# A change to a kernel

A Trainium2 kernel in Tile. Each change is traced through the code before it is run; then its result is given, and at the end why.

## The kernel

This version passes the check below.

~~~python
from contextlib import ExitStack
import numpy as np
import concourse.bass as bass
import concourse.tile as tile
from concourse import mybir
from concourse._compat import with_exitstack
F32 = mybir.dt.float32
AF = mybir.ActivationFunctionType
ALU = mybir.AluOpType
AX = mybir.AxisListType
PSUM = bass.MemoryType.PSUM
DRAM = bass.MemoryType.DRAM
P = 128
C = 128
H = 128
W = 128
HW = H * W
CD = 64
HD = 8
MID = 4
L = 8
G = 16
DI = 32
DS = 16
KC = 4
NG = 4
LP = 4
NH = 2
BN_EPS = 1e-5
GN_EPS = 1e-5
NRM_EPS = 1e-6
KEEP = 1.0e30
NF = W // 2 + 1
def _fields(widths):
    at, out = 0, {}
    for name, n in widths:
        out[name] = (at, n)
        at += n
    return out, at
C0, C0_N = _fields([
    ("ident", P), ("fwd", P), ("cos", P), ("sin", P), ("nsin", P), ("inv", P),
    ("eighth", P), ("mask", P), ("nmask", P),
])
C1, C1_N = _fields([
    ("ident", P), ("spread", LP * P), ("gather", LP * DI), ("taps", KC * L), ("same4", LP),
    ("group", P), ("ends", 2 * DI), ("place", NH * P),
])
W0, W0_N = _fields([
    ("bn1_g", 1), ("bn1_b", 1), ("bn1_m", 1), ("bn1_v", 1), ("tau", 1),
    ("cg1_w", 2 * MID), ("cg1_b", MID), ("cgbn_g", MID), ("cgbn_b", MID), ("cgbn_m", MID),
    ("cgbn_v", MID), ("cg2_w", CD * MID), ("cg2_b", CD), ("conv_w", 9 * CD),
])
W1, W1_N = _fields([
    ("conv_b", 1), ("gn_w", 1), ("gn_b", 1), ("conv1d_b", 1), ("dt_b", 1), ("D", 1), ("xp_dt", 1),
    ("in_w", 2 * DI), ("conv1d_w", KC * DI), ("dt_w", DI), ("xp_b", DS), ("xp_c", DS),
    ("A_log", P), ("out_w", G), ("conv_w", 9 * C),
])
def _constants():
    i = np.arange(P)
    c0 = np.zeros((P, C0_N), np.float64)
    def put(c, fields, name, v):
        at, n = fields[name]
        c[:, at:at + n] = np.asarray(v, np.float64).reshape(P, n)
    ang = 2.0 * np.pi * ((i[:, None] * i[None, :]) % P) / P
    cos, sin = np.cos(ang), np.sin(ang)
    re, im = np.arange(NF), np.arange(1, NF - 1)
    sin[:, [0, NF - 1]] = 0.0
    sin[[0, NF - 1], :] = 0.0
    put(c0, C0, "ident", np.eye(P))
    put(c0, C0, "fwd", np.concatenate([cos[:, re], -sin[:, im]], 1))
    put(c0, C0, "cos", cos)
    put(c0, C0, "sin", sin)
    put(c0, C0, "nsin", -sin)
    twice = np.where((re == 0) | (re == NF - 1), 1.0, 2.0)
    put(c0, C0, "inv", np.concatenate([cos[re] * twice[:, None], 2.0 * sin[im]], 0) / HW)
    head = (i[:, None] // HD == i[None, :] // HD).astype(np.float64)
    put(c0, C0, "eighth", head / HD)
    put(c0, C0, "mask", head)
    put(c0, C0, "nmask", (head - 1.0) * KEEP)
    c1 = np.zeros((P, C1_N), np.float64)
    put(c1, C1, "ident", np.eye(P))
    k, col = i % DI, np.arange(P) % 8
    put(c1, C1, "spread", np.stack([k[:, None] == col[None, :] * LP + l for l in range(LP)], 1))
    put(c1, C1, "gather", np.stack(
        [(i % 8)[:, None] * LP + l == np.arange(DI)[None, :] for l in range(LP)], 1))
    tok = i // G
    put(c1, C1, "taps", np.stack(
        [tok[:, None] - np.arange(L)[None, :] + KC - 1 == k for k in range(KC)], 1))
    put(c1, C1, "same4", (i % LP)[:, None] == np.arange(LP)[None, :])
    item = np.where(i // DI < LP - 1, i // DI, LP)
    put(c1, C1, "ends", np.stack([
        (i % 2 == q)[:, None] & (item[:, None] == np.arange(DI)[None, :] % LP) for q in range(2)], 1))
    put(c1, C1, "place", np.stack([
        (i[:, None] // LP == i[None, :] // LP) & (np.array(to)[i % LP][:, None] == i[None, :] % LP)
        for to in ((0, LP, LP, LP), (LP, LP - 2, LP - 1, LP - 1))], 1))
    put(c1, C1, "group", (i[:, None] // 32 == i[None, :] // 32) / 32.0)
    return c0.astype(np.float32), c1.astype(np.float32)
def _taps(dil):
    t = [(ky, kx) for ky in range(3) for kx in range(3)]
    t.remove((1, 1))
    return [(ky * 3 + kx, (ky - 1) * dil, (kx - 1) * dil) for ky, kx in [(1, 1)] + t]
def _conv_taps(nc, outs, wt, srcs, base, r, dil, k0=0, k1=9):
    taps = _taps(dil)
    for n in range(k0, k1):
        t, dy, dx = taps[n]
        a, b = max(0, -(r + dy)), min(4, H - (r + dy))
        wa, wb = max(0, -dx), min(W, W - dx)
        for out, src in zip(outs, srcs):
            nc.tensor.matmul(
                out[:, a:b, wa:wb], wt[:, t, :],
                src[:, r + dy + a - base:r + dy + b - base, wa + dx:wb + dx],
                start=(n == 0), stop=(n == len(taps) - 1),
            )
@with_exitstack
def layer0(ctx, tc, x, w0, c0, x1):
    nc = tc.nc
    B = x.shape[0]
    const = ctx.enter_context(tc.tile_pool(name="l0_const", bufs=1))
    big = ctx.enter_context(tc.tile_pool(name="l0_big", bufs=1))
    ct = const.tile([P, C0_N], F32, name="l0_ct")
    wt = const.tile([P, W0_N], F32, name="l0_wt")
    nc.scalar.dma_start(wt, w0)
    nc.scalar.dma_start(ct, c0)
    def cf(name):
        at, n = C0[name]
        return ct[:, at:at + n]
    def wf(name):
        at, n = W0[name]
        return wt[:, at:at + n]
    convw = wf("conv_w").rearrange("p (t c) -> p t c", c=CD)
    def bn(g, v, m, beta, extra, n, name):
        s = const.tile([P, n], F32, name=f"{name}_s")
        t = const.tile([P, n], F32, name=f"{name}_t")
        nc.vector.tensor_scalar(s, v, BN_EPS, None, ALU.add)
        nc.scalar.activation(s, s, AF.Sqrt)
        nc.vector.reciprocal(s, s)
        nc.vector.tensor_mul(s, s, g)
        if extra is None:
            nc.vector.tensor_mul(t, m, s)
            nc.vector.tensor_sub(t, beta, t)
        else:
            nc.vector.tensor_sub(t, extra, m)
            nc.vector.tensor_mul(t, t, s)
            nc.vector.tensor_add(t, t, beta)
        return s, t
    bs, bt = bn(wf("bn1_g"), wf("bn1_v"), wf("bn1_m"), wf("bn1_b"), None, 1, "bn1")
    gs, gt = bn(wf("cgbn_g"), wf("cgbn_v"), wf("cgbn_m"), wf("cgbn_b"), wf("cg1_b"), MID, "cgbn")
    w2, b2 = wf("cg2_w"), wf("cg2_b")
    w2r = w2.rearrange("p (c m) -> p c m", m=MID)
    tau_hw = const.tile([P, 1], F32, name="tau_hw")
    nc.vector.tensor_scalar(tau_hw, wf("tau"), float(HW), None, ALU.mult)
    CH = 16
    feat = big.tile([P, H, W], F32, name="feat")
    fT = big.tile([P, P, H], F32, name="fT")
    mT = big.tile([P, H, 2 * MID], F32, name="mT")
    pT = big.tile([P, P], F32, name="pT")
    RW = 6
    NW = H // RW
    RX = RW + 6
    NP = 2 * CD // 4
    START = 3
    def first_rows():
        return [feat[:, H - (2 - b) * RX:H - (1 - b) * RX, :] for b in range(2)]
    def first_load(p):
        for b, xt in enumerate(first_rows()):
            nc.vector.memset(xt[:, 0:3, :], 0.0)
            nc.sync.dma_start(xt[:, 3:RX, :], x[2 * p + b, :, 0:RX - 3, :])
    w_mid = const.tile([P, 2, 3, CD], F32, name="w_mid")
    w_sum = const.tile([P, 3, CD], F32, name="w_sum")
    nc.vector.tensor_add(w_sum, convw[:, 0:3, :], convw[:, 6:9, :])
    nc.vector.tensor_scalar(w_sum, w_sum, 0.5, None, ALU.mult)
    for k, half in ((0, 0.5), (1, -0.5)):
        nc.vector.scalar_tensor_tensor(w_mid[:, k], convw[:, 3:6, :], half, w_sum, ALU.mult, ALU.add)
    w_four = (convw[:, 0:3, :], w_mid[:, 0], w_mid[:, 1], convw[:, 6:9, :])
    w_hid = const.tile([P, 32], F32, name="w_hid")
    nc.vector.memset(w_hid, 0.0)
    nc.vector.tensor_copy(w_hid[:, 0:2 * MID], wf("cg1_w"))
    def convolve(p):
        with tc.tile_pool(name="l0_x", bufs=2) as xp, \
                tc.tile_pool(name="l0_v", bufs=1) as vp, \
                tc.tile_pool(name="l0_t", bufs=2) as tp, \
                tc.tile_pool(name="l0_pc", bufs=1, space=PSUM) as pc, \
                tc.tile_pool(name="l0_pt", bufs=2, space=PSUM) as pt, \
                tc.tile_pool(name="l0_pm", bufs=1, space=PSUM) as pm:
            xins, vs, waiting, rowwise = {}, {}, [], {}
            FOUR = (1, 2, 0, 3)
            def load(g):
                if g == 0:
                    xins[0] = first_rows()
                    return
                lo = g * RW - 3
                n = min(RX, H - lo)
                xins[g] = []
                for b in range(2):
                    xt = xp.tile([P, RX, W], F32, name=f"xin{b}")
                    nc.sync.dma_start(xt[:, :n, :], x[2 * p + b, :, lo:lo + n, :])
                    if g < NW and n < RX:
                        nc.gpsimd.memset(xt[:, n:RX, :], 0.0)
                    xins[g].append(xt)
            def combine(g):
                for j in FOUR:
                    for b in range(2):
                        xt = xins[g][b]
                        v = vs[b, j] = vp.tile([P, 3, W], F32, name=f"v{b}{j}")
                        r0, r1, r2, r3 = (xt[:, 3 * k:3 * k + 3, :] for k in range(4))
                        eng = nc.vector if g == 0 and b == 0 else nc.gpsimd
                        if j == 1:
                            eng.tensor_add(v, r1, r2)
                        else:
                            eng.tensor_sub(v, *{0: (r0, r2), 2: (r2, r1), 3: (r1, r3)}[j])
            def columns_of(kx):
                dx = (kx - 1) * 3
                return max(0, -dx), min(W, W - dx), dx
            def block(g):
                m = {}
                for j in FOUR:
                    m[j] = pc.tile([P, 3, W], F32, name=f"m{j}")
                    for kx in (1, 0, 2):
                        wa, wb, dx = columns_of(kx)
                        for b in range(2):
                            nc.tensor.matmul(
                                m[j][b * CD:(b + 1) * CD, :, wa:wb], w_four[j][:, kx, :],
                                vs[b, j][:, :, wa + dx:wb + dx], start=(kx == 1), stop=(kx == 2))
                r = g * RW
                both = vp.tile([P, 2, 3, W], F32, name="both")
                low = vp.tile([P, 3, W], F32, name="low")
                nc.scalar.copy(low, m[2])
                nc.vector.tensor_add(both[:, 0], m[1], low)
                nc.vector.tensor_sub(both[:, 1], m[1], low)
                nc.vector.tensor_add(feat[:, r:r + 3, :], m[0], both[:, 0])
                nc.vector.tensor_sub(feat[:, r + 3:r + RW, :], both[:, 1], m[3])
                f = feat[:, r:r + RW, :]
                nc.scalar.activation(f, f, AF.Gelu, bias=bt, scale=bs)
            def rest():
                r, xt = NW * RW, xins[NW]
                m = pc.tile([P, 3, W], F32, name="m0")
                for ky in (1, 0):
                    for kx in (1, 0, 2):
                        wa, wb, dx = columns_of(kx)
                        for b in range(2):
                            nc.tensor.matmul(
                                m[b * CD:(b + 1) * CD, 0:H - r, wa:wb], convw[:, ky * 3 + kx, :],
                                xt[b][:, 3 * ky:3 * ky + H - r, wa + dx:wb + dx],
                                start=(ky == 1 and kx == 1), stop=(ky == 0 and kx == 2))
                nc.scalar.activation(feat[:, r:H, :], m[:, 0:H - r, :], AF.Gelu, bias=bt, scale=bs)
            def turn(r):
                tps = pt.tile([P, 4, P], F32, name="tps")
                for j in range(4):
                    nc.tensor.transpose(tps[:, j, :], feat[:, r + j, :], cf("ident"))
                nc.vector.tensor_copy(fT[:, :, r:r + 4], tps.rearrange("p j c -> p c j"))
                rowwise[r] = tp.tile([P, 4, P], F32, name="ft4")
                nc.scalar.copy(rowwise[r], tps)
                hidden_back()
                if r % CH + 4 == CH:
                    hidden_inputs(r + 4 - CH)
            def hidden_inputs(r0):
                mps = pm.tile([P, 4, W], F32, name="mps")
                for q in range(4):
                    nc.tensor.matmul(
                        mps[32 * q:32 * q + 32], w_hid, feat[:, r0 + 4 * q:r0 + 4 * q + 4, :],
                        start=True, stop=True)
                ms = vp.tile([P, 4, W], F32, name="ms")
                nc.scalar.copy(ms, mps)
                waiting.append((r0, ms))
            def hidden_back():
                while waiting:
                    r0, ms = waiting.pop()
                    tps = pt.tile([P, 4, P], F32, name="tps")
                    for j in range(4):
                        nc.tensor.transpose(tps[:, j, :], ms[:, j, :], cf("ident"))
                    nc.vector.tensor_copy(
                        mT[:, r0:r0 + CH, :].rearrange("p (q j) m -> p j q m", j=4),
                        tps.rearrange("p j (q k) -> p j q k", q=4)[:, :, :, 0:2 * MID])
            def products(r):
                f = rowwise.pop(r)
                for j in range(4):
                    nc.tensor.matmul(gram, f[:, j, :], f[:, j, :], start=(r + j == 0), stop=(r + j == H - 1))
            for g in range(3):
                load(g)
            combine(0)
            turned = summed = 0
            for g in range(NW + 2):
                ready = min(H, g * RW)
                if g < NW:
                    block(g)
                elif g == NW:
                    rest()
                if g + 1 < NW:
                    combine(g + 1)
                if g + 3 <= NW:
                    load(g + 3)
                while summed < turned:
                    products(summed)
                    summed += 4
                while turned + 4 <= ready:
                    turn(turned)
                    turned += 4
            hidden_back()
            while summed < turned:
                products(summed)
                summed += 4
    def spectral(p):
        with tc.tile_pool(name="l0_f1", bufs=1) as f1, \
                tc.tile_pool(name="l0_f2", bufs=2) as f2, \
                tc.tile_pool(name="l0_f3", bufs=3) as f3, \
                tc.tile_pool(name="l0_p1", bufs=1, space=PSUM) as p1:
            mid = slice(1, NF - 1)
            hid = f1.tile([P, 2, MID, NF], F32, name="hid")
            gm = f1.tile([P, P], F32, name="gm")
            dg = f1.tile([P, P], F32, name="dg")
            rn = f1.tile([P, 1], F32, name="rn")
            mx = f1.tile([P, 1], F32, name="mx")
            fas, cgs, zs, xgs, mix = {}, {}, {}, {}, {}
            def rows(key, src, j0):
                ps = p1.tile([P, 4, P], F32, name="ps")
                for k in range(4):
                    nc.tensor.matmul(
                        ps[:, k], src[:, j0 + k] if src is fT else src[:, :, j0 + k], cf("fwd"),
                        start=True, stop=True)
                fas[key] = f2.tile([P, 4, P], F32, name="fa")
                nc.scalar.copy(fas[key], ps)
            def columns(key, which):
                a, out = fas.pop(key), []
                for name, of_re, of_im in (("er", "cos", "sin"), ("ei", "nsin", "cos"))[:which]:
                    e = p1.tile([P, 4, NF], F32, name=name)
                    nc.tensor.matmul(
                        e, cf(of_re), a[:, :, 0:NF], start=True, stop=False, skip_group_check=True)
                    nc.tensor.matmul(
                        e[:, :, mid], cf(of_im), a[:, :, NF:P], start=False, stop=True,
                        skip_group_check=True)
                    out.append(e)
                return out
            def hidden(b):
                er, = columns(("m", b), 1)
                for m in range(MID):
                    nc.scalar.activation(
                        hid[:, b, m, :], er[:, m, :], AF.Gelu, bias=gt[:, m:m + 1], scale=gs[:, m:m + 1])
            def place(n):
                return n * 4 // CD, n * 4 % CD
            def gate_begin(n):
                b, c = place(n)
                cgs[n] = f3.tile([P, 4, NF], F32, name="cg")
                for i in range(4):
                    k = (c + i) * MID
                    nc.scalar.activation(
                        cgs[n][:, i, :], hid[:, b, 0, :], AF.Identity, bias=b2[:, c + i:c + i + 1],
                        scale=w2[:, k:k + 1])
            def gate_end(n):
                b, c = place(n)
                eng = nc.vector if n == 0 else nc.gpsimd
                for m in range(1, MID):
                    t = f2.tile([P, 4, NF], F32, name="cgt")
                    eng.tensor_mul(
                        t, hid[:, b, m:m + 1, :].broadcast_to([P, 4, NF]),
                        w2r[:, c:c + 4, m:m + 1].broadcast_to([P, 4, NF]))
                    eng.tensor_add(cgs[n], cgs[n], t)
            def gate_close(n):
                nc.scalar.activation(cgs[n], cgs[n], AF.Sigmoid)
            def gated(n, e):
                er, ei = e
                cg = cgs.pop(n)
                gp = f1.tile([P, 2, 4, P], F32, name="gp")
                nc.vector.tensor_mul(gp[:, 0, :, 0:NF], er, cg)
                nc.vector.tensor_mul(gp[:, 1, :, NF:P], er[:, :, mid], cg[:, :, mid])
                nc.vector.tensor_mul(gp[:, 1, :, 0:NF], ei, cg)
                nc.vector.scalar_tensor_tensor(
                    gp[:, 0, :, NF:P], ei[:, :, mid], -1.0, cg[:, :, mid], ALU.mult, ALU.mult)
                return gp
            def columns_back(n, gp):
                zps = p1.tile([P, 4, P], F32, name="zps")
                for i in range(4):
                    nc.tensor.matmul(zps[:, i, :], gp[:, 0, i, :], cf("cos"), start=True, stop=False)
                    nc.tensor.matmul(zps[:, i, :], gp[:, 1, i, :], cf("nsin"), start=False, stop=True)
                zs[n] = f2.tile([P, 4, P], F32, name="z")
                nc.vector.tensor_copy(zs[n], zps)
            def rows_back(n):
                (b, c), z = place(n), zs.pop(n)
                ops = p1.tile([P, 4, W], F32, name="ops")
                for i in range(4):
                    nc.tensor.matmul(ops[:, i, :], z[:, i, :], cf("inv"), start=True, stop=True)
                og, xg = f2.tile([P, 4, W], F32, name="og"), xgs.pop(n)
                nc.scalar.activation(ops, ops, AF.Abs)
                nc.vector.tensor_add(og, ops, xg)
                nc.sync.dma_start(
                    x1[2 * p + b][CD + c:CD + c + 4, :, :].rearrange("c h w -> h c w"), og)
            def load_gate(n):
                if n < NP:
                    b, c = place(n)
                    xgs[n] = f3.tile([P, 4, W], F32, name="xg")
                    nc.sync.dma_start(
                        xgs[n], x[2 * p + b, CD + c:CD + c + 4, :, :].rearrange("c h w -> h c w"))
            order = [r0 + j for r0 in range(H - CH, -1, -CH) for j in range(0, CH, 4)]
            def load_mixture(r0):
                mix[r0] = f2.tile([P, CH, W], F32, name="xr")
                for b in range(2):
                    nc.sync.dma_start(
                        mix[r0][b * CD:(b + 1) * CD], x[2 * p + b, 0:CD, r0:r0 + CH, :])
            def mixture():
                if not order:
                    return
                r = order.pop(0)
                r0 = r // CH * CH
                pf = p1.tile([P, 2, 4, W], F32, name="pf")
                nc.tensor.matmul(pf[:, 0], pT, feat[:, r:r + 4, :], start=True, stop=True)
                nc.tensor.matmul(pf[:, 1], cf("eighth"), feat[:, r:r + 4, :], start=True, stop=True)
                sq = f2.tile([P, 4, W], F32, name="sq")
                nc.scalar.activation(sq, pf[:, 0], AF.Square)
                nc.scalar.activation(pf[:, 1], pf[:, 1], AF.Square)
                nc.vector.tensor_add(feat[:, r:r + 4, :], pf[:, 1], sq)
                if r + 4 == r0 + CH:
                    done.append(r0)
            done = []
            def roots():
                while done:
                    r0 = done.pop(0)
                    f = feat[:, r0:r0 + CH, :]
                    nc.scalar.activation(f, f, AF.Sqrt)
                    nc.gpsimd.tensor_add(f, f, mix.pop(r0))
                    for b in range(2):
                        nc.sync.dma_start(x1[2 * p + b][0:CD, r0:r0 + CH, :], f[b * CD:(b + 1) * CD])
                    if r0 >= 2 * CH:
                        load_mixture(r0 - 2 * CH)
            def softmax(k):
                if k == 0:
                    nc.vector.tensor_copy(gm, gram)
                    nc.vector.tensor_mul(dg, gm, cf("ident"))
                    nc.vector.tensor_reduce(rn, dg, AX.X, ALU.add)
                    nc.vector.tensor_scalar(rn, rn, float(HW), NRM_EPS, ALU.mult, ALU.add)
                    nc.scalar.activation(rn, rn, AF.Sqrt)
                    nc.vector.reciprocal(rn, rn)
                    nc.vector.tensor_scalar(gm, gm, rn, None, ALU.mult)
                elif k == 1:
                    t = p1.tile([P, 2, 4, W], F32, name="pf")
                    nc.tensor.transpose(t[:, 0, 0, :], gm, cf("ident"))
                    nc.vector.tensor_scalar(gm, t[:, 0, 0, :], rn, tau_hw, ALU.mult, ALU.mult)
                    nc.vector.tensor_mul(gm, gm, cf("mask"))
                    nc.vector.tensor_add(gm, gm, cf("nmask"))
                    nc.vector.tensor_reduce(mx, gm, AX.X, ALU.max)
                    nc.vector.tensor_scalar(gm, gm, mx, None, ALU.subtract)
                    nc.scalar.activation(gm, gm, AF.Exp)
                elif k == 2:
                    nc.vector.tensor_reduce(rn, gm, AX.X, ALU.add)
                    nc.vector.reciprocal(rn, rn)
                    nc.vector.tensor_scalar(gm, gm, rn, None, ALU.mult)
                    t = p1.tile([P, 2, 4, W], F32, name="pf")
                    nc.tensor.transpose(t[:, 0, 0, :], gm, cf("ident"))
                    nc.vector.tensor_copy(pT, t[:, 0, 0, :])
            for n in range(3):
                load_gate(n)
            rows(("m", 0), mT, 0)
            hidden(0)
            rows(("m", 1), mT, MID)
            gate_begin(0)
            rows(0, fT, 0)
            hidden(1)
            gate_end(0)
            gate_close(0)
            load_mixture(H - CH)
            load_mixture(H - 2 * CH)
            for n in range(NP + 1):
                if n < NP:
                    e = columns(n, 2)
                    gp = gated(n, e)
                    for k in (1, 2) if n == 0 else (n + 2,):
                        if k < NP:
                            gate_begin(k)
                            gate_end(k)
                    if n + 1 < NP:
                        b, c = place(n + 1)
                        rows(n + 1, fT, b * CD + c)
                if n > 0:
                    rows_back(n - 1)
                if n == NP:
                    break
                if n >= START:
                    mixture()
                else:
                    softmax(n)
                columns_back(n, gp)
                if n + 1 < NP:
                    gate_close(n + 1)
                if n >= START and n % 2 == 0:
                    mixture()
                roots()
                load_gate(n + 3)
                if n == NP - 5 and 2 * p + 2 < B:
                    first_load(p + 1)
            assert not order
    p_g = ctx.enter_context(tc.tile_pool(name="l0_pg", bufs=1, space=PSUM))
    gram = p_g.tile([P, P], F32, name="gram")
    E = mybir.EngineType
    with tc.manual_schedule(engines={E.PE, E.Activation, E.DVE, E.Pool, E.SP}):
        first_load(0)
        for p in range(B // 2):
            convolve(p)
            spectral(p)
@with_exitstack
def layer1(ctx, tc, x1, w1, c1, out):
    nc = tc.nc
    B = len(x1)
    const = ctx.enter_context(tc.tile_pool(name="l1_const", bufs=1))
    dram = ctx.enter_context(tc.tile_pool(name="l1_dram", bufs=2, space=DRAM))
    ct = const.tile([P, C1_N], F32, name="l1_ct")
    wt = const.tile([P, W1_N], F32, name="l1_wt")
    nc.scalar.dma_start(wt, w1)
    nc.scalar.dma_start(ct, c1)
    def cf(name):
        at, n = C1[name]
        return ct[:, at:at + n]
    def wf(name):
        at, n = W1[name]
        return wt[:, at:at + n]
    convw = wf("conv_w").rearrange("p (t c) -> p t c", c=C)
    same4 = cf("same4")
    gather = cf("gather").rearrange("p (l d) -> p l d", d=DI)
    ends = cf("ends").rearrange("p (q d) -> p q d", d=DI)
    place = cf("place").rearrange("p (h c) -> p h c", c=P)
    m_u = cf("spread").rearrange("p (l c) -> p l c", c=P)
    m_x = const.tile([P, NH, DI, LP], F32, name="m_x")
    m_z = const.tile([P, NH, DI, LP], F32, name="m_z")
    m_dt = const.tile([P, DI, LP], F32, name="m_dt")
    m_o = const.tile([P, NH, LP, G], F32, name="m_o")
    m_bc = const.tile([P, 2, LP, DS], F32, name="m_bc")
    m_d = const.tile([P, P], F32, name="m_d")
    m_a = const.tile([P, LP, P], F32, name="m_a")
    a_exp = const.tile([P, P], F32, name="a_exp")
    in_x, in_z = wf("in_w")[:, 0:DI], wf("in_w")[:, DI:2 * DI]
    taps = cf("taps").rearrange("p (k l) -> p k l", l=L)
    w_k = wf("conv1d_w").rearrange("p (k d) -> p k d", d=DI)
    with tc.tile_pool(name="l1_prep", bufs=2) as prep:
        for k in range(KC):
            wk = prep.tile([P, DI], F32, name="wk")
            nc.vector.tensor_mul(wk, w_k[:, k, :], in_x)
            for l in range(L):
                tap = taps[:, k, l:l + 1]
                mx = m_x[:, l // LP, :, l % LP]
                if k == 0:
                    nc.vector.tensor_scalar(mx, wk, tap, None, ALU.mult)
                else:
                    nc.vector.scalar_tensor_tensor(mx, wk, tap, mx, ALU.mult, ALU.add)
        for l in range(L):
            nc.vector.tensor_scalar(
                m_z[:, l // LP, :, l % LP], in_z, taps[:, KC - 1, l:l + 1], None, ALU.mult)
        for l in range(LP):
            nc.vector.tensor_scalar(
                m_dt[:, :, l], wf("dt_w"), wf("xp_dt"), same4[:, l:l + 1], ALU.mult, ALU.mult)
            nc.vector.tensor_scalar(m_bc[:, 0, l, :], wf("xp_b"), same4[:, l:l + 1], None, ALU.mult)
            nc.vector.tensor_scalar(m_bc[:, 1, l, :], wf("xp_c"), same4[:, l:l + 1], None, ALU.mult)
        for hf in range(NH):
            for l in range(LP):
                nc.vector.tensor_scalar(m_o[:, hf, l, :], wf("out_w"), same4[:, l:l + 1], None, ALU.mult)
        nc.vector.tensor_scalar(m_d, cf("ident"), wf("D"), None, ALU.mult)
        nc.scalar.activation(a_exp, wf("A_log"), AF.Exp)
        for l in range(LP):
            nc.vector.scalar_tensor_tensor(m_a[:, l, :], a_exp, -1.0, m_u[:, l, :], ALU.mult, ALU.mult)
    m_xh = m_x.rearrange("p f d l -> p f (d l)")
    m_zh = m_z.rearrange("p f d l -> p f (d l)")
    m_dtf = m_dt.rearrange("p d l -> p (d l)")
    m_bcf = m_bc.rearrange("p b l n -> p b (l n)")
    m_of = m_o.rearrange("p f l g -> p f (l g)")
    CH = 8
    RB = 4
    N = RB * C
    GP = 2
    wk1 = ctx.enter_context(tc.tile_pool(name="l1_w1", bufs=1))
    wk2 = ctx.enter_context(tc.tile_pool(name="l1_w2", bufs=2))
    wk3 = ctx.enter_context(tc.tile_pool(name="l1_w3", bufs=3))
    hp = ctx.enter_context(tc.tile_pool(name="l1_h", bufs=9))
    hcp = ctx.enter_context(tc.tile_pool(name="l1_hc", bufs=9))
    p_s = ctx.enter_context(tc.tile_pool(name="l1_ps", bufs=1, space=PSUM))
    p_m = ctx.enter_context(tc.tile_pool(name="l1_pm", bufs=1, space=PSUM))
    p_y = ctx.enter_context(tc.tile_pool(name="l1_py", bufs=1, space=PSUM))
    blocks = [(b, r) for b in range(B) for r in range(0, H, RB)]
    nb = len(blocks)
    taps9 = _taps(1)
    ROWS = {("bb", 0): (0, 4), ("bb", 1): (4, 6), ("cc", 0): (1, 4), ("cc", 1): (4, 8)}
    st8 = {i: {} for i in range(-1, nb)}
    xins, stats, gns, tails = {}, {}, {}, []
    LAST = (3, 6)
    BY_POOL = (4, 5)
    def tiles_of(wide):
        return [slice(0, P)] if wide else [slice(q * DI, (q + 1) * DI) for q in range(P // DI)]
    def live(i):
        return 0 <= i < nb
    def misc():
        return p_m.tile([P, RB, W], F32, name="pm")
    def flat(t):
        return t.rearrange("p a b -> p (a b)")
    def pair(slot):
        return p_s.tile([P, GP, N], F32, name=f"s{slot}")
    def load(i):
        b, r = blocks[i]
        if r % CH == 0:
            lo, hi = max(0, r - 1), min(H, r + CH + 1)
            xin = wk2.tile([P, CH + 2, W], F32, name="xin")
            nc.sync.dma_start(xin[:, :hi - lo, :], x1[b][:, lo:hi, :])
            xins[b, r // CH] = xin, lo
        st8[i]["xin"] = xins[b, r // CH]
    def conv(i, k, wide):
        d = st8[i]
        if k == 0:
            d["pm"] = misc()
        (xin, lo), r = d["xin"], blocks[i][1]
        t, dy, dx = taps9[k]
        a, b = max(0, -(r + dy)), min(RB, H - (r + dy))
        wa, wb = max(0, -dx), min(W, W - dx)
        for c in tiles_of(wide):
            nc.tensor.matmul(
                d["pm"][c, a:b, wa:wb], convw[:, t, c], xin[:, r + dy + a - lo:r + dy + b - lo, wa + dx:wb + dx],
                start=(k == 0), stop=(k == len(taps9) - 1), skip_group_check=True)
    def biased(i):
        d = st8[i]
        d["y"] = wk1.tile([P, RB, W], F32, name="y")
        nc.scalar.activation(d["y"], d["pm"], AF.Identity, bias=wf("conv_b"))
    def turn(i):
        d = st8[i]
        d["pm"] = misc()
        for j in range(RB):
            nc.tensor.transpose(d["pm"][:, j, :], d["y"][:, j, :], cf("ident"))
    def turned(i):
        d = st8[i]
        d["yT"] = wk1.tile([P, N], F32, name="yT")
        nc.scalar.copy(d["yT"], flat(d["pm"]))
    def project_x(i, slot, wide):
        d = st8[i]
        d["ps"] = pair(slot)
        for hf in range(NH):
            for c in tiles_of(wide):
                nc.tensor.matmul(d["ps"][c, hf], m_xh[:, hf, c], d["yT"], start=True, stop=True)
    def silu_x(i):
        d = st8[i]
        d["xc"] = wk3.tile([P, NH, N], F32, name="xc")
        nc.scalar.activation(d["xc"], d["ps"], AF.Silu, bias=wf("conv1d_b"))
    def project_z(i, slot):
        d = st8[i]
        d["pz"] = pair(slot)
        for hf in range(NH):
            k = slice(hf * P // 2, (hf + 1) * P // 2)
            nc.tensor.matmul(d["pz"][:, hf], m_zh[k, hf, :], d["yT"][k], start=True, stop=True)
    def silu_z(i):
        d = st8[i]
        d["zs"] = wk3.tile([P, NH, N], F32, name="zs")
        nc.scalar.activation(d["zs"], d["pz"], AF.Silu)
    def project_dt(i, hf, wide):
        d = st8[i]
        d["pm"] = misc()
        for c in tiles_of(wide):
            nc.tensor.matmul(flat(d["pm"])[c], m_dtf[:, c], d["xc"][:, hf, :], start=True, stop=True)
    def softplus(i, hf):
        d = st8[i]
        d["dt", hf] = wk2.tile([P, N], F32, name=f"dt{hf}")
        nc.scalar.activation(d["dt", hf], flat(d["pm"]), AF.Softplus, bias=wf("dt_b"))
    def inputs(i, hf):
        d = st8[i]
        d["u", hf] = wk1.tile([P, N], F32, name=f"u{hf}")
        nc.gpsimd.tensor_mul(d["u", hf], d["dt", hf], d["xc"][:, hf, :])
    def project_bc(i, k):
        d = st8[i]
        d["pm"] = misc()
        for q in range(4):
            a = q % 2 * DI
            nc.tensor.matmul(
                flat(d["pm"])[q * DI:(q + 1) * DI], m_bcf[:, k, a:a + DI], d["xc"][:, q // 2, :],
                start=True, stop=True)
    def states(i, k):
        d, name = st8[i], "bc"[k]
        d[name] = (wk1, wk2)[k].tile([P, N], F32, name=f"all_{name}")
        nc.scalar.copy(d[name], flat(d["pm"]))
    def lay_states(i, hf, k):
        d, name = st8[i], ("bb", "cc")[k]
        t0, t1 = ROWS[name, hf]
        v = wk1.tile([P, t1 - t0, N], F32, name=f"{name}{hf}")
        for t in range(t0, t1):
            nc.sync.dma_start(
                v[:, t - t0, :], d["bc"[k]][t * DS:(t + 1) * DS, :].unsqueeze(1).broadcast_to([DS, 8, N]))
        d[name, hf] = v
    def store_inputs(i, t):
        d = st8[i]
        d["uw", t] = dram.tile([NG, 8, N], F32, name=f"uw{t}")
        u = d["u", t // LP].rearrange("(d l) n -> l d n", l=LP)
        nc.sync.dma_start(d["uw", t].rearrange("g k n -> (g k) n"), u[t % LP])
    def lay_inputs(i, t):
        d = st8[i]
        v = wk1.tile([P, NG, N], F32, name="ud")
        for g in range(NG):
            if t * GP + g // GP in BY_POOL:
                nc.sync.dma_start(v[:, g, :], d["uw", t][g].unsqueeze(0).broadcast_to([DS, 8, N]))
        d["ud", t] = v
    def spread(i, s, slot, m, name, src):
        d, t, k = st8[i], s // GP, s % GP
        d[name, s] = pair(slot)
        for q in range(GP):
            a = (k * GP + q) * DI
            nc.tensor.matmul(
                d[name, s][:, q], m[a:a + DI, t % LP, :], d[src, t // LP][a:a + DI, :], start=True, stop=True)
    def spread_a(i, s, slot):
        spread(i, s, slot, m_a, "da", "dt")
    def spread_u(i, s, slot):
        spread(i, s, slot, m_u, "ups", "u")
    def exps(i, s):
        da = st8[i]["da", s]
        nc.scalar.activation(da, da, AF.Exp)
    def state_row(i, name, t):
        k = t - ROWS[name, t // LP][0]
        return st8[i][name, t // LP][:, k:k + 1, :].broadcast_to([P, GP, N])
    def inject(i, s):
        d, t = st8[i], s // GP
        h = d["h", s] = hp.tile([P, GP, N], F32, name="h")
        if s in BY_POOL:
            k = s % GP * GP
            nc.gpsimd.tensor_mul(h, d["ud", t][:, k:k + GP, :], state_row(i, "bb", t))
        else:
            nc.vector.tensor_mul(h, d["ups", s], state_row(i, "bb", t))
    def decay(i, s):
        d = st8[i]
        da = d["da", s]
        if s >= GP * (L - 1):
            nc.vector.tensor_mul(d["hc", s], da, d["hc", s])
        elif s >= GP * (L - 2):
            h = d["h", s] = hp.tile([P, GP, N], F32, name="h")
            nc.vector.tensor_mul(h, da, d["h", s - GP])
        else:
            nc.vector.tensor_mul(da, da, d["h", s - GP])
    def add(i, s):
        d = st8[i]
        h = d["h", s]
        nc.vector.tensor_add(h, d["da", s], h)
    def weigh(i, s):
        d, t = st8[i], s // GP
        hc = d["hc", s] = hcp.tile([P, GP, N], F32, name="hc")
        nc.gpsimd.tensor_mul(hc, d["h", s if t < L - 1 else s - GP], state_row(i, "cc", t))
    def cross(i, s):
        d = st8[i]
        cr = d["cr", s] = hcp.tile([P, GP, N], F32, name="hc")
        nc.vector.tensor_mul(cr, d["da", s], d["cbx"].broadcast_to([P, GP, N]))
    def lay_ends(i):
        d = st8[i]
        d["bcs"] = wk1.tile([P, 2, N // 2], F32, name="bcs")
        if i < 0:
            nc.vector.memset(d["bcs"], 0.0)
            return
        for k in range(2):
            src = d["bc"[k]].rearrange("p (q c) -> p q c", c=N // 2)
            t = (L - 2, L - 1)[k]
            nc.sync.dma_start(d["bcs"][DI:3 * DI, k, :], src[(L - 2) * DS:L * DS])
            nc.sync.dma_start(d["bcs"][3 * DI:4 * DI, k, :], src[t * DS:(t + 1) * DS])
    def lay_first(i):
        d, nx = st8[i], st8[min(i + 1, nb - 1)]
        for k in range(2):
            src = nx["bc"[k]].rearrange("p (q c) -> p q c", c=N // 2)
            nc.sync.dma_start(d["bcs"][0:DI, k, :], src[0:DS])
    def lay_own(i):
        d = st8[i]
        d["us"] = wk1.tile([P, N], F32, name="us")
        if i < 0:
            nc.vector.memset(d["us"], 0.0)
            return
        us = d["us"].rearrange("(d j) n -> j d n", j=LP)
        u = d["u", 1].rearrange("(d l) n -> l d n", l=LP)
        for j, l in ((1, LP - 2), (2, LP - 1), (3, LP - 2)):
            nc.sync.dma_start(us[j], u[l])
    def lay_own_first(i):
        d, nx = st8[i], st8[min(i + 1, nb - 1)]
        us = d["us"].rearrange("(d j) n -> j d n", j=LP)
        u = nx["u", 0].rearrange("(d l) n -> l d n", l=LP)
        nc.sync.dma_start(us[0], u[0])
    def end_products(i):
        d = st8[i]
        d["cb"] = wk1.tile([P, N // 2], F32, name="cb")
        nc.gpsimd.tensor_mul(d["cb"], d["bcs"][:, 0, :], d["bcs"][:, 1, :])
    def lay_cross(i):
        d = st8[i]
        d["cbx"] = wk1.tile([P, 1, N], F32, name="cbx")
        cb = d["cb"].rearrange("(i n q) c -> i q n c", n=DS, q=2)[3]
        for q in range(2):
            nc.sync.dma_start(
                d["cbx"][:, 0, q * (N // 2):(q + 1) * (N // 2)],
                cb[q].unsqueeze(1).broadcast_to([DS, 8, N // 2]))
    def ends_sum(i):
        d = st8[i]
        pm = d["pm"] = misc()
        for g in range(NG if i >= 0 else 0):
            nc.tensor.matmul(
                flat(pm)[g * DI:(g + 1) * DI], gather[:, LP - 1, :], d["cr", GP * (L - 1) + g // GP][:, g % GP],
                start=True, stop=False, skip_group_check=True)
        for q in range(2):
            for g in range(NG):
                nc.tensor.matmul(
                    flat(pm)[g * DI:(g + 1) * DI, q * (N // 2):(q + 1) * (N // 2)], ends[:, q, :], d["cb"],
                    start=i < 0, stop=True, skip_group_check=True)
    def own_terms(i):
        d = st8[i]
        d["own"] = wk2.tile([P, N], F32, name="own")
        nc.vector.tensor_mul(d["own"], flat(d["pm"]), d["us"])
    def own_add(i, hf):
        d = st8[i]
        own = st8[i - 1 + hf]["own"]
        for g in range(NG):
            a = slice(g * DI, (g + 1) * DI)
            nc.tensor.matmul(d["yps"][a], place[:, hf, a], own, start=False, stop=False, skip_group_check=True)
    def skip(i, hf):
        d = st8[i]
        d["yps"] = p_y.tile([P, N], F32, name="yps")
        if i == 0 and hf == 0:
            nc.tensor.matmul(d["yps"], m_d, d["xc"][:, hf, :], start=True, stop=False, skip_group_check=True)
        else:
            nc.scalar.mul(d["yps"], d["xc"][:, hf, :], wf("D"))
    def collect(i, t):
        d = st8[i]
        for g in range(NG):
            nc.tensor.matmul(
                d["yps"][g * DI:(g + 1) * DI], gather[:, t % LP, :], d["hc", GP * t + g // GP][:, g % GP],
                start=False, stop=t in LAST, skip_group_check=True)
    def gated(i, hf):
        d = st8[i]
        d["ym", hf] = wk1.tile([P, N], F32, name=f"ym{hf}")
        nc.vector.tensor_mul(d["ym", hf], d["yps"], d["zs"][:, hf, :])
    def project_out(i, k):
        d = st8[i]
        if k == 0:
            d["pm"] = misc()
        for n in range(k * RB, (k + 1) * RB):
            j, hf = n // NH, n % NH
            nc.tensor.matmul(
                d["pm"][:, j, hf * (W // 2):(hf + 1) * (W // 2)], d["ym", hf][:, j * C:(j + 1) * C], m_of[:, hf, :],
                start=True, stop=True)
    def result(i):
        d, (b, r) = st8[i], blocks[i]
        if r == 0:
            gns[b] = dram.tile([C, H, W], F32, name="gn")
            stats[b] = wk2.tile([P, 2, H // RB], F32, name="st")
        d["xr"] = wk1.tile([P, RB, W], F32, name="xr")
        nc.scalar.activation(d["xr"], d["pm"], AF.Identity, accum_out=stats[b][:, 0, r // RB:r // RB + 1])
    def spread_of(i):
        d, (b, r) = st8[i], blocks[i]
        away = wk2.tile([P, 1], F32, name="away")
        sq = wk1.tile([P, RB, W], F32, name="sq")
        k = slice(r // RB, r // RB + 1)
        nc.scalar.mul(away, stats[b][:, 0, k], -1.0 / N)
        nc.scalar.activation(sq, d["xr"], AF.Square, bias=away, accum_out=stats[b][:, 1, k])
    def keep(i):
        d, (b, r) = st8[i], blocks[i]
        nc.sync.dma_start(gns[b][:, r:r + RB, :], d["xr"])
    def norm_of(b):
        mv = wk2.tile([P, 2], F32, name="mv")
        gmv = wk2.tile([P, 2], F32, name="gmv")
        dv = wk2.tile([P, 1], F32, name="dv")
        sc = wk2.tile([P, 1], F32, name="sc")
        bi = wk2.tile([P, 1], F32, name="bi")
        nr = H // RB
        st, dm = stats[b], wk1.tile([P, nr], F32, name="dm")
        nc.vector.tensor_reduce(mv[:, 0:1], st[:, 0], AX.X, ALU.add)
        nc.vector.tensor_scalar(mv[:, 0:1], mv[:, 0:1], 1.0 / HW, None, ALU.mult)
        nc.vector.tensor_scalar(dm, st[:, 0], 1.0 / N, mv[:, 0:1], ALU.mult, ALU.subtract)
        nc.vector.tensor_mul(dm, dm, dm)
        nc.vector.scalar_tensor_tensor(dm, dm, float(N), st[:, 1], ALU.mult, ALU.add)
        nc.vector.tensor_reduce(mv[:, 1:2], dm, AX.X, ALU.add)
        nc.vector.tensor_scalar(mv[:, 1:2], mv[:, 1:2], 1.0 / HW, None, ALU.mult)
        ps = misc().rearrange("p a b -> p (a b)")
        nc.tensor.matmul(ps[:, 0:2], cf("group"), mv, start=True, stop=True)
        nc.vector.tensor_copy(gmv, ps[:, 0:2])
        nc.vector.tensor_sub(dv, mv[:, 0:1], gmv[:, 0:1])
        nc.vector.tensor_mul(dv, dv, dv)
        ps = misc().rearrange("p a b -> p (a b)")
        nc.tensor.matmul(ps[:, 0:1], cf("group"), dv, start=True, stop=True)
        nc.vector.tensor_scalar(sc, ps[:, 0:1], gmv[:, 1:2], GN_EPS, ALU.add, ALU.add)
        nc.scalar.activation(sc, sc, AF.Sqrt)
        nc.vector.reciprocal(sc, sc)
        nc.vector.tensor_mul(sc, sc, wf("gn_w"))
        nc.vector.tensor_mul(bi, gmv[:, 0:1], sc)
        nc.vector.tensor_sub(bi, wf("gn_b"), bi)
        tails.extend((b, r, sc, bi) for r in range(0, H, RB))
    def norm(i):
        b, r = blocks[i]
        if r + RB == H and b + 1 < B:
            norm_of(b)
    loaded, active, summed = [], [], []
    def last_load(i):
        if tails:
            b, r, sc, bi = tails.pop(0)
            v = wk2.tile([P, RB, W], F32, name="v")
            res = wk2.tile([P, RB, W], F32, name="res")
            nc.sync.dma_start(v, gns[b][:, r:r + RB, :])
            nc.sync.dma_start(res, x1[b][:, r:r + RB, :])
            loaded.append((b, r, sc, bi, v, res))
    def last_act(i):
        if loaded:
            b, r, sc, bi, v, res = loaded.pop(0)
            nc.scalar.activation(v, v, AF.Silu, bias=bi, scale=sc)
            active.append((b, r, v, res))
    def last_sum(i):
        if active:
            b, r, v, res = active.pop(0)
            nc.gpsimd.tensor_add(res, res, v)
            summed.append((b, r, res))
    def last_store(i):
        if summed:
            b, r, res = summed.pop(0)
            nc.sync.dma_start(out[b, :, r:r + RB, :], res)
    FIRST = (lay_ends, lay_first, lay_own, lay_own_first, end_products, ends_sum, own_terms)
    ORDER = (
        (load, 4), (store_inputs, 0, 2), (last_store, -2), (exps, -1, 10), (lay_first, -1), (end_products, -1),
        (exps, -1, 13), (lay_own, -1), (add, -1, 11), (conv, 2, 0, 0), (project_z, 1, 0), (silu_z, 1),
        (decay, -1, 10), (decay, -1, 13), (conv, 2, 1, 0), (add, -1, 10), (weigh, -1, 8), (spread_u, 0, 2, 2),
        (spread_a, -1, 15, 1), (gated, -1, 0), (inject, 0, 2), (spread_a, -1, 12, 0), (conv, 2, 2, 0),
        (exps, -1, 15), (lay_cross, -1), (weigh, -1, 15), (lay_inputs, 0, 2), (weigh, -1, 13), (weigh, -1, 10),
        (project_x, 1, 2, 0), (exps, -1, 12), (lay_states, 0, 1, 0), (silu_x, 1), (decay, -1, 15),
        (decay, -1, 12), (cross, -1, 15), (conv, 2, 3, 0), (spread_u, 0, 1, 0), (spread_a, 0, 2, 1),
        (spread_u, 0, 7, 2), (exps, 0, 2), (inject, 0, 1), (conv, 2, 4, 0), (skip, -1, 1), (spread_u, 0, 3, 0),
        (inputs, 0, 1), (inject, 0, 7), (spread_a, -1, 14, 2), (exps, -1, 14), (conv, 2, 5, 0),
        (collect, -1, 4), (decay, 0, 2), (inject, 0, 3), (conv, 2, 6, 0), (weigh, -1, 14), (add, 0, 2),
        (spread_a, 0, 3, 0), (lay_states, 0, 0, 1), (spread_u, 0, 8, 1), (cross, -1, 14), (conv, 2, 7, 0),
        (last_act, -1), (lay_ends, 0), (weigh, -1, 11), (decay, -1, 14), (collect, -1, 5), (inject, 0, 8),
        (weigh, -1, 12), (exps, 0, 3), (decay, 0, 3), (conv, 2, 8, 0), (keep, -2), (spread_u, 0, 9, 1),
        (spread_a, 0, 4, 2), (lay_own_first, -1), (add, 0, 3), (biased, 2), (inject, 0, 4), (norm, -3),
        (turn, 2), (exps, 0, 4), (inject, 0, 9), (decay, 0, 4), (last_load, 0), (turned, 2),
        (spread_a, 0, 6, 0), (exps, 0, 6), (spread_of, -2), (ends_sum, -1), (weigh, 0, 2), (spread_a, 0, 5, 1),
        (add, 0, 4), (own_terms, -1), (exps, 0, 5), (inject, 0, 5), (decay, 0, 6), (spread_u, 0, 6, 2),
        (project_dt, 1, 0, 0), (inject, 0, 6), (decay, 0, 5), (collect, -1, 7), (spread_a, 0, 7, 2),
        (collect, -1, 6), (softplus, 1, 0), (exps, 0, 7), (project_bc, 1, 0), (weigh, 0, 3), (own_add, -1, 1),
        (lay_states, 0, 1, 1), (inputs, 1, 0), (states, 1, 0), (add, 0, 6), (last_sum, -1), (weigh, 0, 4),
        (add, 0, 5), (decay, 0, 7), (gated, -1, 1), (spread_u, 0, 11, 1), (spread_a, 0, 8, 0), (skip, 0, 0),
        (add, 0, 7), (project_bc, 1, 1), (weigh, 0, 5), (exps, 0, 8), (inject, 0, 11), (collect, 0, 1),
        (decay, 0, 8), (spread_u, 0, 10, 2), (lay_states, 1, 0, 0), (states, 1, 1), (weigh, 0, 7),
        (spread_a, 0, 9, 1), (inject, 0, 10), (add, 0, 8), (project_dt, 1, 1, 0), (own_add, 0, 0),
        (exps, 0, 9), (decay, 0, 9), (collect, 0, 2), (spread_a, 0, 11, 0), (softplus, 1, 1), (add, 0, 9),
        (spread_u, 1, 0, 2), (project_out, -1, 0), (inject, 1, 0), (weigh, 0, 6), (project_out, -1, 1),
        (exps, 0, 11), (result, -1), (spread_a, 0, 10, 1), (decay, 0, 11), (spread_a, 0, 13, 2), (weigh, 0, 9),
        (collect, 0, 3),
    )
    TR = 2 * RB
    ends_of = [(nb // (H // RB) - 1, r) for r in range(0, H, TR)]
    held = {}
    def tail_load(k):
        if k < len(ends_of):
            b, r = ends_of[k]
            v = hp.tile([P, TR, W], F32, name="h")
            res = hcp.tile([P, TR, W], F32, name="hc")
            nc.sync.dma_start(v, gns[b][:, r:r + TR, :])
            nc.sync.dma_start(res, x1[b][:, r:r + TR, :])
            held[k] = v, res
    def tail(k, sc, bi):
        (b, r), (v, res) = ends_of[k], held.pop(k)
        nc.scalar.activation(v, v, AF.Silu, bias=bi, scale=sc)
        nc.vector.tensor_add(res, res, v)
        nc.sync.dma_start(out[b, :, r:r + TR, :], res)
    AHEAD = 6
    E = mybir.EngineType
    with tc.manual_schedule(engines={E.PE, E.Activation, E.DVE, E.Pool, E.SP}):
        for i in range(-4, nb + 3):
            for f, ahead, *k in ORDER:
                if live(i + ahead) or i + ahead == -1 and f in FIRST:
                    f(i + ahead, *k)
        i = nb
        while tails or loaded or active or summed:
            last_load(i)
            last_act(i)
            last_sum(i)
            last_store(i)
        assert not tails
        for k in range(AHEAD):
            tail_load(k)
        b = ends_of[0][0]
        norm_of(b)
        _, _, sc, bi = tails[0]
        for k in range(len(ends_of)):
            tail(k, sc, bi)
            tail_load(k + AHEAD)
def network(tc, x, w0, w1, c0, c1, out):
    B = x.shape[0]
    with tc.tile_pool(name="dram", bufs=1, space=DRAM) as dram:
        x1 = [dram.tile([C, H, W], F32, name=f"x1_{b}") for b in range(B)]
        layer0(tc, x, w0, c0, x1)
        layer1(tc, x1, w1, c1, out)
def _laid_out(a):
    def rows(v, n):
        return np.tile(np.asarray(v).reshape(1, -1), (n, 1))
    def column(v):
        return np.tile(np.asarray(v).reshape(-1), P // np.asarray(v).size).reshape(P, 1)
    def spread(v):
        return np.repeat(np.asarray(v).reshape(-1), LP).reshape(P, 1)
    def taps(v):
        v = np.asarray(v)
        return v.transpose(1, 2, 3, 0).reshape(v.shape[1], -1)
    def packed(fields, n, parts):
        w = np.zeros((P, n), np.float32)
        for name, v in parts.items():
            at, k = fields[name]
            w[:, at:at + k] = v.reshape(P, k)
        return w
    q = {k[len("L0_conv_"):]: np.asarray(v) for k, v in a.items() if k.startswith("L0_conv_")}
    cg1 = np.zeros((2, CD, 2, MID), np.float32)
    for b in range(2):
        cg1[b, :, b, :] = q["cg1_w"].reshape(MID, CD).T
    parts = {k: column(q[k]) for k in ("bn1_g", "bn1_b", "bn1_m", "bn1_v")}
    parts |= {k: rows(q[k], P) for k in ("cg1_b", "cgbn_g", "cgbn_b", "cgbn_m", "cgbn_v", "cg2_w", "cg2_b")}
    parts |= {
        "tau": column(np.repeat(q["tau"].reshape(-1), HD)),
        "cg1_w": cg1,
        "conv_w": taps(q["conv_w"]),
    }
    w0 = packed(W0, W0_N, parts)
    q = {k[len("L1_conv_"):]: np.asarray(v) for k, v in a.items() if k.startswith("L1_conv_")}
    xp = q["x_proj_w"]
    parts = {k: column(q[k]) for k in ("conv_b", "gn_w", "gn_b")}
    parts |= {
        "conv1d_b": spread(q["conv1d_b"]),
        "D": spread(q["D"]),
        "dt_b": spread(q["dt_proj_b"]),
        "xp_dt": spread(xp[0]),
        "in_w": np.tile(q["in_proj_w"].T, (L, 1)),
        "conv1d_w": rows(q["conv1d_w"].reshape(DI, KC).T, P),
        "dt_w": rows(q["dt_proj_w"], P),
        "xp_b": np.repeat(xp[1:1 + DS].T, LP, axis=0),
        "xp_c": np.repeat(xp[1 + DS:1 + 2 * DS].T, LP, axis=0),
        "A_log": np.repeat(q["A_log"].reshape(NG, DI // NG, DS).transpose(0, 2, 1).reshape(NG, P), DI, axis=0),
        "out_w": np.repeat(q["out_proj_w"].T, LP, axis=0),
        "conv_w": taps(q["conv_w"]),
    }
    w1 = packed(W1, W1_N, parts)
    return w0, w1
def kernel(**inputs):
    import concourse.bacc as bacc
    from concourse.bass_utils import run_bass_kernel_spmd
    c0, c1 = _constants()
    w0, w1 = _laid_out(inputs)
    arrays = {"x": np.ascontiguousarray(inputs["x"]), "w0": w0, "w1": w1, "c0": c0, "c1": c1}
    nc = bacc.Bacc("TRN2", target_bir_lowering=False, num_devices=1)
    args = [nc.dram_tensor(n, a.shape, F32, kind="ExternalInput").ap() for n, a in arrays.items()]
    out = nc.dram_tensor("out", arrays["x"].shape, F32, kind="ExternalOutput").ap()
    with tile.TileContext(nc) as tc:
        network(tc, *args, out)
    r = run_bass_kernel_spmd(nc, [arrays], core_ids=[0])
    return r.results[0]["out"]
~~~

## The check

Each version is built for the chip and then run in the instruction-level simulator with its race detector on. The run must end, and the outputs must be finite and agree with the reference within bounds. A version can fail by a data race, a semaphore race, a deadlock, NaN or inf, wrong values, a read of memory that it has not written, or a refusal by the build. The simulator fills memory that was never written with NaN and refuses most reads of bytes that still belong to an earlier tile. Tile gives a tile its slot at its first write; tiles of one tag take their slots in the order in which the code first writes them, while other ready work may be reordered; a deadlock over slots is found when the kernel is built.

## Change 1, to the kernel above

~~~diff
--- before.py
+++ after.py
@@ -944,13 +944,27 @@
         nc.scalar.activation(v, v, AF.Silu, bias=bi, scale=sc)
         nc.vector.tensor_add(res, res, v)
         nc.sync.dma_start(out[b, :, r:r + TR, :], res)
-    AHEAD = 6
+    AHEAD = 9
+    TAKES = (inject, decay, weigh, cross)
+    last_i = nb - 1 - min(ahead for f, ahead, *_ in ORDER if f in TAKES)
+    last_at = max(at for at, (f, ahead, *_) in enumerate(ORDER) if f in TAKES and last_i + ahead == nb - 1)
+    MORE = 4
     E = mybir.EngineType
     with tc.manual_schedule(engines={E.PE, E.Activation, E.DVE, E.Pool, E.SP}):
         for i in range(-4, nb + 3):
-            for f, ahead, *k in ORDER:
+            more = nb - MORE <= i < nb
+            if more:
+                last_load(i)
+            for at, (f, ahead, *k) in enumerate(ORDER):
                 if live(i + ahead) or i + ahead == -1 and f in FIRST:
                     f(i + ahead, *k)
+                if (i, at) == (last_i, last_at):
+                    for k in range(AHEAD):
+                        tail_load(k)
+            if more:
+                last_act(i)
+                last_sum(i)
+                last_store(i)
         i = nb
         while tails or loaded or active or summed:
             last_load(i)
@@ -958,8 +972,6 @@
             last_sum(i)
             last_store(i)
         assert not tails
-        for k in range(AHEAD):
-            tail_load(k)
         b = ends_of[0][0]
         norm_of(b)
         _, _, sc, bi = tails[0]
~~~

### Trace

1. The hunks in order.
   - `AHEAD = 9` (was 6): the tail loads held at once, in `hp` tag `h` and `hcp` tag `hc`, 9 slots each.
   - `TAKES`, `last_i`, `last_at`: Python values picking one point in the loop over `ORDER`; `MORE = 4` picks the four trips of the extra calls.
   - In the loop, for `nb - 4 <= i < nb`: an extra `last_load(i)` before `ORDER`, which touches `wk2` tags `v` and `res` and reads DRAM `gns` and `x1`.
   - At `(last_i, last_at)`: `tail_load(0..8)`, 18 DMAs on the SP queue into `h` and `hc`.
   - After `ORDER` in the same four trips: extra `last_act`, `last_sum`, `last_store`.
   - The old prefetch loop of six `tail_load` calls before `norm_of(b)` is removed.

2. The insertion point. The smallest `ahead` among inject, decay, weigh and cross is -1, so `last_i = nb`. The last entry of those kinds with -1 is `(weigh, -1, 12)`, following `(inject, 0, 8)`. No later entry allocates from `h` or `hc` for block nb-1, so the tail tiles come after every scan tile of those tags.

3. Is the DRAM data of the nine early loads written? `ends_of[k]` covers rows 8k to 8k+7, so k = 0..8 reads rows 0 to 71 of the last image, its blocks 0 to 17. `keep(i-2)` has stored up to block nb-3 before this point, image rows up to 119. The later `keep` calls for nb-2 and nb-1 write rows 120 to 127, which do not overlap these rows. The bytes exist. The later loads k = 9..15 are emitted inside the final loop, after every `keep`.

4. Do the 18 DMAs wedge SP at i = nb? For tag `h`, all accessors of block nb-1, the last being `weigh` 12, are already emitted, so nine slots come free. For tag `hc`, six tiles still have later readers: hc 12, 13, 14, 15 and the cross tiles 14, 15.
   - Three slots are free after `(collect, -1, 5)`. The fourth `res` of the tail waits for PE to run `ends_sum`, `collect 7` and `collect 6`.
   - Behind the tail loads on SP sit `keep(nb-2)` and `lay_own_first(nb-1)`. The latter feeds `own_terms` on DVE, then `own_add` on PE.
   - PE order is `ends_sum`, `collect 7`, `collect 6`, then `own_add`. The first three need `cb`, `cr`, `hc` and `yps`, and none needs `us`. They run and free the six slots, and SP moves on.
   
   No cycle arises here.

5. Slots in the final loop. `tail(k)` finishes its reads and stores `res` before `tail_load(k + 9)` is emitted, so the tenth `h` and tenth `hc` find their predecessor's accessors ahead of them. This holds with 9 slots.

6. The extra `last_load` and its two-slot tags. `wk2` has `bufs=2`, and `v` and `res` there are separate tags. The calls in `ORDER`, in position, are `(last_store, -2)` near the front, `(last_act, -1)`, `(last_load, 0)` and `(last_sum, -1)`.
   - With nb = 32B, `norm(i-3)` calls `norm_of(B-2)` at i = nb-30 and extends `tails` by 32. `(last_load, 0)` comes after `(norm, -3)`, so the first load is made in that same trip: `loaded` holds 1.
   - Trip nb-29: the store finds nothing, the act pops the first entry, the load adds the second, the sum moves the first to `summed`. End state: `loaded` 1, `summed` 1.
   - Trip nb-28: `last_store` pops `summed`, the act takes the loaded entry, the load adds one, the sum adds one. The end state is again `loaded` 1, `summed` 1. Every later ordinary trip is the same.

7. What that state holds in `res`. The sum is written in place by `nc.gpsimd.tensor_add(res, res, v)`, and the store `nc.sync.dma_start(out[b, :, r:r + RB, :], res)` reads it. Between trips two `res` tiles are live: X, summed but not yet stored, and Y, loaded but not yet summed. Both slots are taken. The passing order works because `last_store` emits X's store on SP before `last_load` emits the next load on SP.

8. Trip i = nb-4. Loads made so far run from i = nb-30 to nb-5, 26 of 32, so six tails remain and `if tails:` is true. The new first statement calls `last_load(i)` before any entry of `ORDER`.
   - It creates Z's `v` and `res`. `v` gets a slot: X's `v` was last read by the add in trip nb-5.
   - `nc.sync.dma_start(res, x1[b][:, r:r + RB, :])` is Z's first write and needs a `res` slot. Y still awaits its sum and its store. X still awaits its store.
   - X's store is emitted afterwards, by `(last_store, -2)` in the same trip, also through `nc.sync`.

9. Can something put X's store ahead of Z's load? The section is `tc.manual_schedule` with `E.SP` in its engines, and both DMAs are on SP, so their order is the order of the code. A tile's slot is released only after all its accessors. Z's load waits for X's store, and X's store stands behind Z's load on SP. Another engine cannot help: X's only outstanding access is that store, and Y's outstanding accesses end in a store that is later still on SP. The cycle closes on two slots.

10. The other additions of those trips. The extra act, sum and store at the trip's end would drain entries in a legal order with legal engines: ACT in SBUF, Pool in SBUF, SP to DRAM. They come too late to free X for the load at the trip's start. The tile shapes are unchanged, so no space is added.

11. Weighing. The early tail prefetch, its rows and its `hc` waits close. The extra `last_load` at the head of trip nb-4 asks for a third `res` tile out of two slots, while the store that would free one sits later on the same in-order queue. This is certain for every even batch of at least 2 and does not depend on timing. The forecast is a slot deadlock, found when the kernel is built.

Verdict before the run: it deadlocks (chance of passing: 4 in 100).

### Result

The version deadlocked.

~~~text
DeadlockException: Deadlock detected!
Tile res_112796 (needed by I-112798, InstDMACopy from kernel.py::884) is waiting for a slot of tag 'res' (without tag= or offset=, a tile's tag is its name) of pool 'l1_w2' (bufs=2); all of that tag's slots are held by res_112224, res_112609.
Tile s0_112889 (needed by I-112890, InstMatmult from kernel.py::694) is waiting for a slot of tag 's0' (without tag= or offset=, a tile's tag is its name) of pool 'l1_ps' (bufs=1); all of that tag's slots are held by s0_112843.
If the tiles on a line above must be live at the same time, raise bufs= for their tag or give some of them another tag.
  line 1043, in kernel: with tile.TileContext(nc) as tc:
~~~

## Trying a fix

Steps 8 and 9 found this fault. `res_112796` is Z's tile of the added `last_load(i)` at the head of trip nb-4, and `res_112224` and `res_112609` are X and Y. A repair can emit X's store before that load. The waiting `s0_112889` likely only follows from the blocked SP queue.

~~~diff
--- before.py
+++ after.py
@@ -954,6 +954,4 @@
         for i in range(-4, nb + 3):
             more = nb - MORE <= i < nb
-            if more:
-                last_load(i)
             for at, (f, ahead, *k) in enumerate(ORDER):
                 if live(i + ahead) or i + ahead == -1 and f in FIRST:
@@ -966,4 +964,5 @@
                 last_sum(i)
                 last_store(i)
+                last_load(i)
         i = nb
         while tails or loaded or active or summed:
~~~

At the trip's end Y is summed, X is stored, then Z takes X's slot. One entry stays loaded and one summed, as `ORDER` expects. Six remaining loads go two per trip, and trip nb-1 drains both lists. A third `res` tile is never live, and no space is added. The remaining risk is the early `tail_load` block, whose nine `hc` tiles wait for collects and sums on PE that the stuck build may not have reached. Chance of passing: 88 in 100.

The patched version passed the check.

The run confirms that the build no longer stops and that the early `tail_load` block passes with `AHEAD = 9`; the patched version was not run on a chip. One sentence of the try names the wrong tiles: X is already stored, and its slot taken by the load of `ORDER`, before the added calls of trip nb-4 run. Those calls activate and sum the entry that `ORDER` loaded and store Y, and the added load then takes Y's slot. The patch cures the fault. It gives up the extra load's head start before `ORDER`, but keeps two loads per added trip until `tails` is empty. By the same count, another place is the head of the trip, with store, load, act and sum in that order; that version was not run.

## Why change 1 failed

The rule comes from the code and from Tile's release of a slot after all accessors: on an in-order queue, the store that frees a slot must be emitted before the load that takes it. `E.SP` is in `tc.manual_schedule`, so the code's order holds there. Before the change, `(last_store, -2)` stood ahead of `(last_load, 0)` in every trip and protected the two slots.

On a chip. The build stops while the instructions are being ordered, so no program exists and nothing reaches a chip.

The trace in hindsight. The forecast before the first run was right, and steps 7 to 9 decided it.

Step 6 is too wide in one place: "Trip nb-29: the store finds nothing". That holds for B = 2. For B of 4 or more, the previous image still leaves one loaded and one summed entry at trip nb-31, so the store finds one. The state after the trip is the same, and B is not printed.

Step 4 asks for too much in one place: the fourth `res` of the tail does not wait for `collect 7` and `collect 6`. `ends_sum` is the last reader of the two cross tiles, so it alone frees the slots for the fourth and the fifth; the four after them wait for the two collects. The step's conclusion stands.

The questions that steps 2 to 5 weigh about `AHEAD = 9` and the early `tail_load` calls are settled for the check by the patched version, which keeps those lines. The trace named no second fault, and the run showed none.

To carry over. When a load is added to or moved within a software pipeline under a manual schedule, count the tiles of its tag that are live at that point. If they hold every slot, check that the last access of one of them does not wait for the load: on the same in-order queue it must be emitted before the load, and on another queue it must not depend on anything that stands behind the load.
